# A change to a kernel

A Trainium2 kernel in raw Bass. Each change is traced through the code before it is run; then its result is given, and at the end why.

## The inputs

The reference program's inputs, by name, type and shape:

~~~text
x: float32 [3125, 256]
src: int32 [50000]
dst: int32 [50000]
edge_attr_64: float32 [50000, 64]
L0_gnn_W1: float32 [64, 256]
L0_gnn_b1: float32 [256]
L0_gnn_W2: float32 [256, 256]
L0_gnn_b2: float32 [256]
L0_gnn_U1: float32 [512, 256]
L0_gnn_c1: float32 [256]
L0_gnn_U2: float32 [256, 256]
L0_gnn_c2: float32 [256]
L0_mix_wq: float32 [256, 256]
L0_mix_wk: float32 [256, 256]
L0_mix_wv: float32 [256, 256]
L0_mix_wo: float32 [256, 256]
L0_mix_bo: float32 [256]
L0_mix_ln_k_g: float32 [64]
L0_mix_ln_k_b: float32 [64]
L0_mix_ln_v_g: float32 [64]
L0_mix_ln_v_b: float32 [64]
L0_ffn_gate_w: float32 [256, 16]
L0_ffn_gate_b: float32 [16]
L0_ffn_w1: float32 [16, 256, 512]
L0_ffn_w2: float32 [16, 256, 512]
L0_ffn_w3: float32 [16, 512, 256]
~~~

## The kernel

This version passes the check below. Parts that the changes do not touch are left out, as marked.

~~~python
import concourse.bass as bass
import concourse.mybir as mybir
from contextlib import ExitStack
f32 = mybir.dt.float32
f32r = mybir.dt.float32r
bf16 = mybir.dt.bfloat16
i32 = mybir.dt.int32
ALU = mybir.AluOpType
ACT = mybir.ActivationFunctionType
X = mybir.AxisListType.X
P = 128
N, D, E, RB = 3125, 256, 50000, 64
DC = D // P
# ... lines 14 to 25 left out
HEADS, HD = 4, 64
# ... lines 27 to 72 left out
def gps_layer(nc, x_d, src_d, dst_d, first_d, rbf_d, W1_d, b1_d, W2_d, b2_d, U1_d, c1_d, U2_d, c2_d,
# ... lines 74 to 78 left out
    with ctx:
# ... lines 80 to 85 left out
        before = sb("before", [P, P])
# ... lines 87 to 100 left out
        wkv = sb("wkv", [P, DC, 2 * D])
# ... lines 102 to 116 left out
        v_p = sb("v_p", [P, DC * 8])
        M = wkv[:, :, 0:D]
# ... lines 119 to 199 left out
        tB = [marks(mem, at, (b - a) * 2 * NS).rearrange("p (n v w) -> p n v w", v=2, w=NS)
              for (mem, at), a, b in zip(((flat3(U1), 0), (flat3(h1f), 0), (flat3(wkv), 0), (big, EV + 4608)),
# ... lines 202 to 226 left out
        s_wkv = sem("wkv_in")
        s_cen = sem("wkv_centred")
# ... lines 229 to 235 left out
        s_dve = sem("vector_steps")
        s_wsum = sem("wkv_heads_summed")
# ... lines 238 to 330 left out
        def _(sp):
            def row(ap, n, parts=P):
                return ap.rearrange("(a n) -> a n", a=1).to_broadcast([parts, n])
# ... lines 334 to 338 left out
            sp.dma_start(basei[:, :], first_d.to_broadcast([P, NG])).then_inc(s_edge, 16)
            sp.dma_start(srcs[:, :], src_d).then_inc(s_src, 16)
            params = [
# ... lines 342 to 345 left out
                (kgb[:, 0, 0:HD], row(kg_d, HD)), (kgb[:, 0, HD:P], row(kg_d, HD)),
                (kgb[:, 1, 0:HD], row(kb_d, HD)), (kgb[:, 1, HD:P], row(kb_d, HD)),
                (vgb[0:HD, 0:1], vg_d.rearrange("(n a) -> n a", a=1)),
                (vgb[HD:P, 0:1], vg_d.rearrange("(n a) -> n a", a=1)),
                (vgb[0:HD, 1:2], vb_d.rearrange("(n a) -> n a", a=1)),
                (vgb[HD:P, 1:2], vb_d.rearrange("(n a) -> n a", a=1)),
# ... lines 352 to 372 left out
            def store_xn2(t):
                sp.wait_ge(s_xn2, t + 1)
                sp.dma_start(xn2_d[t * P:(t + 1) * P, 0:D], xn[t % XN2B]).then_inc(s_xn2st[t % XN2B], 16)
            for v in range(NB):
                for t in range(*XN2AT.get(v, (0, 0))):
                    store_xn2(t)
                for t0, end in CHUNKS:
                    if (end - 1) // 2 == v:
                        sp.wait_ge(s_x1, v + 3)
                        full = min(end, NT - 1)
                        sp.dma_start(out_d[t0 * P:full * P, :].rearrange("(t p) d -> p t d", p=P), x[:, t0:full, :])\
                            .then_inc(s_acc, 16)
                        if end == NT:
                            sp.dma_start(out_d[full * P:N, :], x[0:LAST, full, :]).then_inc(s_acc, 16)
            for t in range(*CHUNKS[-1]):
                store_xn2(t)
            sp.wait_ge(s_wt, 1)
            sp.dma_start(xn2_d[:, D:XW].rearrange("(t p) k -> p t k", p=P), wts).then_inc(s_wst, 16)
            sp.wait_ge(s_texp, 1)
            def load_w(i, p, first=False):
                e = sp.value_load(texp[0:1, ds(i, 1)], min_val=0, max_val=NX - 1)
                for r in range(3):
                    if not first:
                        sp.wait_ge(s_wlo[r], i - 1)
                    if r < 2:
                        for m, w_d in enumerate((w1_d, w2_d)):
                            sp.dma_start(wst[r][p][:, 2 * m:2 * m + 2, :],
                                         w_d[ds(e, 1), :, r * SB:(r + 1) * SB].rearrange("e (c p) h -> p (e c) h", p=P))\
                                .then_inc(s_win[r][p], 16)
                    else:
                        sp.dma_start(wst[r][p], w3_d[ds(e, 1), :, :].rearrange("e (c p) h -> p (e c) h", p=P))\
                            .then_inc(s_win[r][p], 16)
            load_w(0, 0, True)
            load_w(1, 1, True)
            sp.wait_ge(s_texp, 2)
            end = last_pair(sp, lastp)
            with sp.Fori(1, CAPB // 2) as j:
                with sp.If(end > j - 1):
                    load_w(j * 2, 0)
                    load_w(j * 2 + 1, 1)
            for p in range(2):
                sp.wait_ge(s_yst[p], 32 * end + 32)
            sp.sem_inc(s_out, 1)
            sp.wait_ge(s_out, 1)
        @block.gpsimd
        def _(pool):
            made = [0]
            def link(ins):
                made[0] += 1
                ins.then_inc(s_pc, 1)
                pool.wait_ge(s_pc, made[0])
            pool.memset(x[:, NT - 1, :], 0.0).then_inc(s_xpad, 1)
            link(pool.memset(ident[:, :], 0.0))
            link(pool.affine_select(out=ident[:, :], in_=ident[:, :], compare_op=ALU.not_equal, fill=1.0,
                                    base=0, pattern=[[-1, P]], channel_multiplier=1))
            link(pool.memset(ones[:, :], 1.0))
            link(pool.affine_select(out=before[:, :], in_=ones[:, :], compare_op=ALU.is_gt, fill=0.0,
                                    base=0, pattern=[[1, P]], channel_multiplier=-1))
            link(pool.iota(iota[:, :], [[1, FW]], base=0, channel_multiplier=0,
                           allow_small_or_imprecise_dtypes=True))
            link(pool.iota(tile_of[:, :, :], [[1, NT], [0, 2]], base=0, channel_multiplier=0,
                           allow_small_or_imprecise_dtypes=True))
            link(pool.iota(row_of[:, :], [[1, 2]], base=1, channel_multiplier=2,
                           allow_small_or_imprecise_dtypes=True))
            link(pool.affine_select(out=valid[:, :], in_=ones[:, 0:1], compare_op=ALU.is_gt, fill=0.0,
                                    base=LAST, pattern=[[0, 1]], channel_multiplier=-1))
            for p in range(2):
                link(pool.memset(khs[p][:, :, P:P + 2], 1.0))
            link(pool.iota(spare[:, :], [[0, CAPB], [P, SB // P]], base=NP, channel_multiplier=1,
                           allow_small_or_imprecise_dtypes=True))
            pool.sem_inc(s_const, 1)
            def low(halves, of):
                return pool.tensor_tensor(halves[1], of, halves[0].bitcast(f32), ALU.subtract)
            def add_biases(t):
                pool.wait_ge(s_xn, t + 1)
                pool.tensor_tensor(x[:, t, :], x[:, t, :], cb[:, 0, :], ALU.add).then_inc(s_xcb, 1)
            def scale_v(t):
                pool.wait_ge(s_kvr, t + 1)
                pool.wait_ge(s_khp, t + 1)
                pool.tensor_tensor(vhs[t % 2].rearrange("p (h d) -> p h d", d=HD),
# ... lines 453 to 464 stand in the diff
                pool.tensor_copy(dstf[:, :], dsti)
                link(pool.tensor_copy(basef[:, :], basei[:, :]))
                link(pool.tensor_scalar(basef[:, :], basef[:, :], 0.0, float(AW - W), ALU.max, ALU.min))
                pool.tensor_copy(basei[:, :], basef[:, :])
                link(pool.tensor_tensor(g(rel[:, :]), g(dstf[:, :]),
                                        basef[:, :].unsqueeze(2).to_broadcast([P, NG, ET]), ALU.subtract))
                pool.tensor_scalar(cover, rel[:, :], 0.0, None, ALU.is_ge)
                link(pool.tensor_scalar(below, rel[:, :], float(W), None, ALU.is_lt))
                link(pool.tensor_tensor(cover, cover, below, ALU.mult))
            def edges_left():
                link(pool.tensor_scalar(dstf[:, :], dstf[:, :], 1.0, None, ALU.add))
                link(pool.tensor_tensor(cover, dstf[:, :], cover, ALU.mult))
                link(pool.tensor_tensor(dstf[:, :], dstf[:, :], cover, ALU.subtract))
                link(pool.tensor_scalar(dstf[:, :], dstf[:, :], -1.0, None, ALU.add))
# ... lines 479 to 485 stand in the diff
            edges_left()
            for t in range(NT):
                scale_v(t)
                add_biases(t)
            for p in range(XB):
                pool.wait_ge(s_xnst[p], 16 * ((NT + XB - 1 - p) // XB))
            pool.wait_ge(s_src, 16)
            def edges(n0):
                for i in range(NG):
                    pool.wait_ge(s_msg, n0 + max(i + 1, HB))
                    if type(n0) is not int:
                        pool.sem_inc(s_turn, 1)
                    for s in range(ET):
                        col = i * ET + s
                        pool.indirect_dma_start(hg[i % HB][:, s, :], None, xn_d[:, :],
                                                bass.IndirectOffsetOnAxis(srcs[:, col:col + 1], 0))\
                            .then_inc(s_hg[i % HB], 16)
            pool.wait_ge(s_kh, NT)
            pool.wait_ge(s_flag, 1)
            left = pool.value_load(flag[0:1, 0:1], min_val=0, max_val=E)
            edges(0)
            with pool.If(left > 0):
                with pool.Fori(0, NW) as w:
                    edges((w + 1) * NG)
            def node_low(v, q, n=2):
                for k, (halves, src) in enumerate(((xns[q], xnT), (ags[q], agg))):
                    pool.wait_ge(s_nhi, v * 2 + k + 1)
                    last = low([h[:, :, 0:n * P] for h in halves], src[:, :, ds(v * 2 * P, n * P)])
                last.then_inc(s_nlo, 1)
            def silu_low(v, q, n=2):
                pool.wait_ge(s_shi, v + 1)
                low([h[:, :, 0:n * P] for h in sts[q]], sst[q][:, :, 0:n * P]).then_inc(s_slo, 1)
            pool.sem_inc(s_slo, 2)
            for k in range(2):
                for q in range(2):
                    pool.wait_ge(s_nhi, 2 * k + q + 1)
                    low((xns, ags)[k][q], (xnT, agg)[k][:, :, q * 2 * P:(q + 1) * 2 * P])\
                        .then_inc((s_nxl, s_nlo)[k], 1)
            silu_low(0, 0)
            node_low(2, 0)
            with pool.Fori(0, NB // 2 - 2) as j:
                silu_low(j * 2 + 1, 1)
                node_low(j * 2 + 3, 1)
                silu_low(j * 2 + 2, 0)
                node_low(j * 2 + 4, 0)
            silu_low(NB - 4, 1)
            node_low(NB - 2, 1)
            silu_low(NB - 3, 0)
            node_low(NB - 1, 0, 1)
            silu_low(NB - 2, 1)
            silu_low(NB - 1, 0, 1)
            for p in range(XN2B):
                pool.wait_ge(s_xn2st[p], 16 * ((NT + XN2B - 1 - p) // XN2B))
            pool.wait_ge(s_wst, 16)
            pool.wait_ge(s_tabi, 1)
            def gather_slots(i, p):
                pool.wait_ge(s_xsp, i + 1)
                pool.wait_ge(s_wsl, i + 1)
                if type(i) is int and i < 4:
                    at = tab[:, 2 * i:2 * i + 2]
                    pool.sem_inc(s_sidx, 1)
                else:
                    at = idx[p][:, 0:2]
                    pool.tensor_copy(at, tab[:, ds(i * 2, 2)]).then_inc(s_sidx, 1)
                    pool.wait_ge(s_tabi, 1)
                    pool.wait_ge(s_sidx, i + 1)
                for s in range(2):
                    pool.indirect_dma_start(xs[p][:, s, :], None, xn2_d[:, :],
                                            bass.IndirectOffsetOnAxis(at[:, s:s + 1], 0)).then_inc(s_xs[p], 16)
            def scatter_slots(i, jp, p):
                pool.wait_ge(s_tabi, 2)
                pool.tensor_copy(idx[p][:, 2:4], dest[:, ds(i * 2, 2)]).then_inc(s_didx, 1)
                pool.wait_ge(s_tabi, 2)
                pool.wait_ge(s_y, i + 3)
                if not (type(i) is int and i == 0):
                    pool.wait_ge(s_yst[1 - p], (jp + p) * 32)
                pool.wait_ge(s_didx, i + 3)
                pool.sem_inc(s_turn, 1)
                for s in range(2):
                    pool.indirect_dma_start(out_d[:, :], bass.IndirectOffsetOnAxis(idx[p][:, 2 + s:3 + s], 0),
                                            ys[p][:, s, :], None, bounds_check=N - 1, oob_is_err=False,
                                            compute_op=ALU.add).then_inc(s_yst[p], 16)
            pool.sem_inc(s_didx, 2)
            for i in range(4):
                gather_slots(i, i % 2)
            pool.wait_ge(s_texp, 2)
            end = last_pair(pool, lastp)
            pool.wait_ge(s_acc, 16 * (len(CHUNKS) + 1))
            gather_slots(4, 0)
            scatter_slots(0, 0, 0)
            gather_slots(5, 1)
            scatter_slots(1, 0, 1)
            with pool.Fori(3, CAPB // 2) as j:
                with pool.If(end > j - 1):
                    gather_slots(j * 2, 0)
                    scatter_slots(j * 2 - 4, j - 2, 0)
                    gather_slots(j * 2 + 1, 1)
                    scatter_slots(j * 2 - 3, j - 2, 1)
            for k in range(2):
                scatter_slots(end * 2 - 2 + 2 * k, end - 1 + k, 0)
                scatter_slots(end * 2 - 1 + 2 * k, end - 1 + k, 1)
        @block.scalar
        def _(act):
            def row(ap, n, parts=P):
                return ap.rearrange("(a n) -> a n", a=1).to_broadcast([parts, n])
            act.dma_start(wkv[:, :, :], wkvT_d.rearrange("(c p) n -> p c n", p=P)).then_inc(s_wkv, 16)
            act.dma_start(cb[:, 0, :], row(c2_d, D)).then_inc(s_cb, 16)
            act.dma_start(cb[:, 1, :], row(bo_d, D)).then_inc(s_cb, 16)
            act.sem_inc(s_kvd, 2)
            def copy_xt(t):
                act.wait_ge(s_tp, t + 3)
                act.copy(xnT[:, :, t * P:(t + 1) * P], ps[:, t % 2, 0:D].rearrange("p (c q) -> p c q", c=DC))\
                    .then_inc(s_xt, 1)
            def drain_kv(t):
                act.wait_ge(s_kv, t + 3)
                act.copy(kvc[:, t, :], ps[:, 2 + t % 2, :])
                act.wait_ge(s_sq, t + 1)
                act.activation(sq[t % 2], ps[:, 2 + t % 2, :], ACT.Square, scale=1.0 / 8).then_inc(s_kvd, 1)
            def clear(u):
                a, b = u * 2 * D, min((u + 1) * 2 * D, EV)
                if a >= EV:
                    return
                act.wait_ge(s_kh, u + 1)
                act.wait_ge(s_vh, u + 1)
# ... lines 610 to 615 stand in the diff
                if t + 2 < NT:
                    copy_xt(t + 2)
                drain_kv(t)
                if t > KLAG:
                    clear(t - KLAG - 1)
            act.wait_ge(s_par, 16 * NPAR)
            for dst, src in ((W1s[0], W1[:, :]), (W2s[0], W2[:, :, :])):
                act.copy(dst, src).then_inc(s_whi, 1)
            act.sem_inc(s_silu, 4)
            act.wait_ge(s_sq, NT + 2)
            def edges(n0, h0):
                def rbf_high(i, j, p):
                    act.wait_ge(s_rbf[p], (h0 + j + 1) * 16)
                    act.wait_ge(s_w1, (n0 + i) * 2 + 2)
                    act.copy(rbs[p], rbf[p][:, :]).then_inc(s_rhi, 1)
                def silu(i, p):
                    act.wait_ge(s_hlo, n0 + i + 1)
                    for m in range(DC):
                        act.wait_ge(s_w1, (n0 + i) * 2 + 5 + m)
                        act.activation(h1f[:, m, :], ps[:, m, :], ACT.Silu, bias=b1[:, m:m + 1]).then_inc(s_silu, 1)
                    act.wait_ge(s_w2, (n0 + i) * 2 + 2)
                    act.wait_ge(s_silu, (n0 + i) * 2 + 6)
                    act.copy(h1s[p][0], h1f[:, :, :]).then_inc(s_hhi, 1)
                def tanh(i, p):
                    act.wait_ge(s_zb, (n0 + i) * 2 + 6)
                    act.activation(th[p], th[p], ACT.Tanh, scale=0.5).then_inc(s_th, 1)
                rbf_high(0, 0, 0)
                rbf_high(1, 0, 1)
                silu(0, 0)
                rbf_high(2, 1, 0)
                silu(1, 1)
                rbf_high(3, 1, 1)
                def pair(j):
                    silu(j * 2 + 2, 0)
                    tanh(j * 2, 0)
                    rbf_high(j * 2 + 4, j + 2, 0)
                    silu(j * 2 + 3, 1)
                    tanh(j * 2 + 1, 1)
                    rbf_high(j * 2 + 5, j + 2, 1)
                def pair_cast(j):
                    pair(j)
                    if type(n0) is int and 6 <= j < 9:
                        act.wait_ge(s_mv, 3)
                        dst, src = ((U1s[0], U1[:, :, :]), (UMs[0][:, 0:DC, :], U2[:, :, :]),
                                    (UMs[0][:, DC:2 * DC, :], M))[j - 6]
                        act.copy(dst, src).then_inc(s_uhi, 1)
                steps(act, n0, 0, NG // 2 - 2, pair_cast)
                silu(NG - 2, 0)
                tanh(NG - 4, 0)
                silu(NG - 1, 1)
                tanh(NG - 3, 1)
                tanh(NG - 2, 0)
                tanh(NG - 1, 1)
            act.wait_ge(s_flag, 1)
            left = act.value_load(flag[0:1, 0:1], min_val=0, max_val=E)
            edges(0, 0)
            with act.If(left > 0):
                with act.Fori(0, NW) as w:
                    edges((w + 1) * NG, (w + 1) * (NG // 2))
            act.sem_inc(s_us, 2)
            def node_high(v, q, n=2, parts=(0, 1)):
                act.wait_ge(s_ux, v + 1)
                for k in parts:
                    act.copy((xns, ags)[k][q][0][:, :, 0:n * P], (xnT, agg)[k][:, :, ds(v * 2 * P, n * P)])\
                        .then_inc(s_nhi, 1)
            def u1_silu(v, q, n=2):
                act.wait_ge(s_u1, v + 1)
                act.wait_ge(s_slo, v + 1)
                for m in range(DC):
                    last = act.activation(sst[q][:, m, 0:n * P], ps[:, q, m * 2 * P:m * 2 * P + n * P], ACT.Silu,
                                          bias=c1[:, m:m + 1])
                last.then_inc(s_us, 1)
                act.wait_ge(s_us, v + 3)
                act.wait_ge(s_uo, v + 1)
                act.copy(sts[q][0][:, :, 0:n * P], sst[q][:, :, 0:n * P]).then_inc(s_shi, 1)
            def copy_xt2(t, i, bank):
                act.wait_ge(s_tp2, t + 3)
                if i < 2:
                    act.wait_ge(s_lg, NT - 2 if t == NT - 1 else t + 1)
                act.copy(xt2[i], ps[:, bank, 0:D].rearrange("p (c q) -> p c q", c=DC)).then_inc(s_xt2, 1)
# ... lines 696 to 698 left out
            def xn2(t):
# ... lines 700 to 703 left out
                act.activation(xn[t % XN2B], x[:, t, :], ACT.Identity, scale=rstd[:, t:t + 1], bias=nmr[:, t:t + 1])                    .then_inc(s_xn2, 1)
# ... lines 705 to 814 left out
                with act.If(end > j):
                    block_steps(j * 2, j, 0, j)
                    block_steps(j * 2 + 1, j, 1, j + 1)
            block_steps(end * 2, end, 0, end)
            block_steps(end * 2 + 1, end, 1, end + 1, last=True)
            copy_y(end * 2 + 1, end, 1)
        @block.vector
        def _(dve):
            made = [0]
            def link(ins):
                made[0] = made[0] + 1
                ins.then_inc(s_dve, 1)
                dve.wait_ge(s_dve, made[0])
            def rsqrt(y, v, a, b):
                link(dve.tensor_scalar(a.bitcast(i32), v.bitcast(i32), 1, None, ALU.arith_shift_right))
                link(dve.tensor_scalar(y.bitcast(i32), a.bitcast(i32), -1.0, MAGIC, ALU.mult, ALU.add))
                for _ in range(3):
                    link(dve.tensor_tensor(a, y, y, ALU.mult))
                    link(dve.scalar_tensor_tensor(b, a, -0.5, v, ALU.mult, ALU.mult))
                    link(dve.scalar_tensor_tensor(y, b, 1.5, y, ALU.add, ALU.mult))
            def layer_stats(t, n):
                q = slice(t, t + n)
                v = v_c[:, 0:n]
                link(dve.tensor_scalar(v, mv[:, q, 1], EPS, None, ALU.add))
                rsqrt(rstd[:, q], v, v_a[:, 0:n], v_b[:, 0:n])
            def stats(t):
                return dve.bn_stats(st6[:, t, :], x[:, t, :])
            def moments(t):
                return dve.bn_aggr(mv[:, t, :], st6[:, t, :])
            def make_xn(t, nb, ready, stored, used):
                if t >= nb:
                    dve.wait_ge(stored[t % nb], t // nb * 16)
                    dve.wait_ge(used, t - nb + 3)
                dve.tensor_scalar(xn[t % nb], x[:, t, :], mv[:, t, 0:1], rstd[:, t:t + 1],
                                  ALU.subtract, ALU.mult).then_inc(ready, 1)
            def sum_sq(t, p):
                dve.wait_ge(s_kvd, t + 3)
                dve.tensor_reduce(ssq[:, t * 8:t * 8 + 8], sq[p].rearrange("p (h d) -> p h d", d=HD), X, ALU.add)\
                    .then_inc(s_sq, 1)
            def kv_batch(k):
                a, b = KVCUT[k], KVCUT[k + 1]
                return a, b, kvr[:, a * 8:b * 8], r_v[:, 0:(b - a) * 8], r_u[:, 0:(b - a) * 8], r_w[:, 0:(b - a) * 8]
            def kv_seed(k):
                a, b, y, v, u, w = kv_batch(k)
                dve.wait_ge(s_sq, b + 2)
                link(dve.tensor_scalar(v, ssq[:, a * 8:b * 8], EPS, None, ALU.add))
                link(dve.tensor_scalar(u.bitcast(i32), v.bitcast(i32), 1, None, ALU.arith_shift_right))
                link(dve.tensor_scalar(y.bitcast(i32), u.bitcast(i32), -1.0, MAGIC, ALU.mult, ALU.add))
            def kv_step(k, i):
                a, b, y, v, u, w = kv_batch(k)
                link(dve.tensor_tensor(u, y, y, ALU.mult))
                link(dve.scalar_tensor_tensor(w, u, -0.5, v, ALU.mult, ALU.mult))
                link(dve.scalar_tensor_tensor(y, w, 1.5, y, ALU.add, ALU.mult))
                if i == 2:
                    dve.sem_inc(s_kvr, b - a)
            def scale_k(t, p):
                dve.wait_ge(s_kvr, t + 1)
                dve.wait_ge(s_khp, t + 1)
                dve.tensor_tensor(khs[p][:, :, 0:P].rearrange("p j (h d) -> p j h d", d=HD),
                                  kvc[:, t, 0:D].rearrange("p (j h d) -> p j h d", j=2, d=HD),
                                  kvr[:, t * 8:t * 8 + 4].rearrange("p (j h) -> p j h", j=2).unsqueeze(3)
                                  .to_broadcast([P, 2, 2, HD]), ALU.mult).then_inc(s_kh, 1)
            def rbf_low(n0, i, p):
                dve.wait_ge(s_rhi, n0 + i + 1)
                q = slice(RB, P)
                dve.tensor_tensor(rbs[p][q, :], rbf[p][q, :], rbs[p][q, :].bitcast(f32), ALU.subtract)\
                    .then_inc(s_rlo, 1)
            def h1_low(n0, i, p):
                dve.wait_ge(s_hhi, n0 + i + 1)
                dve.tensor_tensor(h1s[p][1], h1f[:, :, :], h1s[p][0].bitcast(f32), ALU.subtract).then_inc(s_hlo, 1)
            dve.sem_inc(s_sq, 2)
            dve.sem_inc(s_rlo, 2)
            dve.sem_inc(s_hlo, 1)
            dve.sem_inc(s_zb, 4)
            dve.sem_inc(s_msg, HB)
            dve.sem_inc(s_agg, 2)
            dve.wait_ge(s_const, 1)
            def get_x(t):
                if t in XCUT:
                    dve.wait_ge(s_x[XCUT.index(t)], 16)
# ... lines 895 to 904 stand in the diff
            layer_stats(0, 4)
            for t in range(3):
                make_xn(t, XB, s_xn, s_xnst, s_tp)
            def weights_low():
                dve.wait_ge(s_whi, 2)
                dve.tensor_tensor(W1s[1], W1[:, :], W1s[0].bitcast(f32), ALU.subtract)
                dve.tensor_tensor(W2s[1], W2[:, :, :], W2s[0].bitcast(f32), ALU.subtract).then_inc(s_wlow, 1)
            def rows(a, b):
                for u in range(a, b):
                    last = get_x(u)
                link(last)
                for u in range(a, b):
                    last = moments(u)
                link(last)
            for t in range(NT + KLAG):
                if t + 3 < NT:
                    if t + 3 == 4:
                        layer_stats(4, 6)
                    if t + 3 == 10:
                        layer_stats(10, NT - 10)
                    make_xn(t + 3, XB, s_xn, s_xnst, s_tp)
                if t == 0:
                    rows(4, 10)
                if 2 <= t < NT + 2:
                    sum_sq(t - 2, t % 2)
                if t >= 5 and t - 1 in KVCUT:
                    kv_seed(KVCUT.index(t - 1) - 1)
                for i in range(3):
                    if t - 1 - i in KVCUT[1:]:
                        kv_step(KVCUT.index(t - 1 - i) - 1, i)
                if t >= KLAG:
                    scale_k(t - KLAG, (t - KLAG) % 2)
                if 1 <= t < 7:
                    rows(10 + 5 * (t - 1) // 2, 10 + 5 * t // 2)
                if t == 14:
                    dve.wait_ge(s_left, 1)
                    dve.tensor_reduce(left_p[:, :], cover, X, ALU.add).then_inc(s_cov, 1)
                if t == 19:
                    dve.wait_ge(s_cov, 2)
                    dve.tensor_copy(flag[:, :], ps[:, 7, 0:1]).then_inc(s_flag, 1)
                if t == NT + 3:
                    weights_low()
                if t == NT + 5:
                    rbf_low(0, 0, 0)
                    rbf_low(0, 1, 1)
            h1_low(0, 0, 0)
            def mix_kv():
                dve.wait_ge(s_kh, NT)
                dve.wait_ge(s_vh, NT)
                link(dve.memset(kvt, 0.0))
                dve.wait_ge(s_mx, 1)
                both = lambda ap: ap.unsqueeze(1).to_broadcast([P, DC, P])
                dve.tensor_copy(kv_s, ps[:, 4:6, P:P + 1].rearrange("p c n -> p (c n)"))
                dve.tensor_tensor(kv_t, ps[:, 4:6, 0:P], both(kgb[:, 0, :]), ALU.mult)
                link(dve.tensor_tensor(kv_r, ps[:, 6, 0:D].rearrange("p (c n) -> p c n", c=DC), both(kgb[:, 0, :]), ALU.mult))
                for c in range(DC):
                    dve.scalar_tensor_tensor(kv_t[:, c, :], kgb[:, 1, :], kv_s[:, c:c + 1], kv_t[:, c, :], ALU.mult, ALU.add)
                link(dve.scalar_tensor_tensor(kv_r, both(kgb[:, 1, :]), float(N), kv_r, ALU.mult, ALU.add))
                link(dve.tensor_scalar(kv_t, kv_t, vgb[:, 0:1], None, ALU.mult))
                for c in range(DC):
                    for h in range(2):
                        q = slice(h * HD, (h + 1) * HD)
                        last = dve.scalar_tensor_tensor(kvt[q, c, q], kv_r[q, c, q], vgb[q, 1:2], kv_t[q, c, q],
                                                        ALU.mult, ALU.add)
                link(last)
                dve.sem_inc(s_mv, 1)
            def mix_a1():
                dve.wait_ge(s_mx, 2)
                link(dve.tensor_copy(A1, ps[:, 4, :].rearrange("p (c n) -> p c n", c=DC)))
                dve.sem_inc(s_mv, 1)
            def mix_m():
                dve.wait_ge(s_mx, 3)
                link(dve.tensor_scalar(M, ps[:, 5, :].rearrange("p (c n) -> p c n", c=DC), 1.0 / N, None, ALU.mult))
                for c in range(DC):
                    q = slice(c * P, (c + 1) * P)
                    link(dve.tensor_tensor(M[:, c, q], M[:, c, q], ident[:, :], ALU.add))
                dve.sem_inc(s_mv, 1)
                dve.wait_ge(s_aggz, 1)
            def update_low(k):
                dve.wait_ge(s_uhi, (1, 1, 2, 3)[k])
# ... lines 985 to 988 left out
                dve.tensor_tensor(halves[1], of, halves[0].bitcast(f32), ALU.subtract).then_inc(s_ulo, 1)
            def edges(n0, w0, w_n, base, rel_t, mix=(nothing, nothing, nothing)):
                def bias(i, p):
                    dve.wait_ge(s_w2, (n0 + i) * 2 + 6)
                    dve.tensor_tensor(th[p].rearrange("p (b s) d -> p b (s d)", b=2), ps[:, 2 + 4 * p:4 + 4 * p, :],
                                      b2bc[:, :, :].rearrange("p s d -> p (s d)").unsqueeze(1)
                                      .to_broadcast([P, 2, 2 * D]), ALU.add).then_inc(s_zb, 2)
                def onehot(i, p):
                    dve.wait_ge(s_sc, n0 + i + 1)
                    dve.tensor_tensor(oh[p][:, :, 0:w_n], iota[:, 0:w_n].unsqueeze(1).to_broadcast([P, ET, w_n]),
                                      rel_t[:, ds(i * ET, ET)].unsqueeze(2).to_broadcast([P, ET, w_n]), ALU.is_equal)
# ... lines 1000 to 1013 left out
                def step(i, h, p, before=3, after=3):
                    bias(i, p)
# ... lines 1016 to 1053 left out
            with dve.If(left > 0):
                with dve.Fori(0, NW) as w:
                    edges((w + 1) * NG, w + 1, FW, lambda i: w * FW, dstf)
                    dve.tensor_scalar(dstf[:, :], dstf[:, :], float(FW), None, ALU.subtract).then_inc(s_cov, 1)
# ... lines 1058 to 1066 left out
            def top(a, b, k):
                q, n = slice(a, b), b - a
                shape = [P, n, NX]
                io = iota[:, 0:NX].unsqueeze(1).to_broadcast(shape)
                eq = t_a[:, 0:n, :]
                if k == 0:
                    dve.wait_ge(s_lgc, b + 2)
                    link(dve.tensor_tensor(lg[:, q, :], lg[:, q, :], gb[:, :].unsqueeze(1).to_broadcast(shape), ALU.add))
# ... lines 1075 to 1077 left out
                link(dve.tensor_reduce(m, lg[:, q, :], X, ALU.max))
                link(dve.tensor_tensor(eq, lg[:, q, :], m.unsqueeze(2).to_broadcast(shape), ALU.is_equal))
                link(dve.scalar_tensor_tensor(eq, eq, -float(NX), io, ALU.mult, ALU.add))
                link(dve.tensor_reduce(v_a[:, 0:n], eq, X, ALU.min))
                link(dve.tensor_tensor(ohk[:, q, k, :], eq, v_a[:, 0:n].unsqueeze(2).to_broadcast(shape), ALU.is_equal))
# ... lines 1083 to 1098 left out
            def picked(r):
# ... lines 1100 to 1104 left out
                link(dve.tensor_tensor(t_b[:, a:b, :, :], ohk[:, a:b, :, :],
                                       of.unsqueeze(2).to_broadcast([P, n, 2, NX]), ALU.mult))
                dve.sem_inc(s_rk, 1)
            def ranks(r):
                a, b = RCUT[r], RCUT[r + 1]
                link(dve.tensor_reduce(hsel[:, a:b, :], t_b[:, a:b, :, :], X, ALU.add))
# ... lines 1111 to 1113 left out
            def low_marks(c):
                a, b = TCUT[c], TCUT[c + 1]
                shape = [P, b - a, P]
                for k in range(2):
                    last = dve.tensor_tensor(tA[k][:, a:b, :], iota[:, 0:P].unsqueeze(1).to_broadcast(shape),
                                             slo[:, a:b, k].unsqueeze(2).to_broadcast(shape), ALU.is_equal)
# ... lines 1120 to 1161 left out
            link(dve.tensor_tensor(exw[:, :], tops[:, 1, :], tops[:, 0, :], ALU.subtract))
# ... lines 1163 to 1173 left out
            link(dve.tensor_tensor(off, cend, c_e, ALU.subtract))
            def experts(a, b):
                shape = [P, b - a, NX]
                link(dve.tensor_tensor(tcmp[:, a:b, :], cend.unsqueeze(1).to_broadcast(shape),
                                       iota[:, a:b].unsqueeze(2).to_broadcast(shape), ALU.is_le))
                link(dve.tensor_reduce(texp_f[:, a:b], tcmp[:, a:b, :], X, ALU.add))
                link(dve.tensor_scalar(texp[:, a:b], texp_f[:, a:b], float(NX - 1), None, ALU.min))
                dve.sem_inc(s_texp, 1)
            def places(a, b):
                n = 2 * (b - a)
                each = lambda ap: ap[:, a:b, :, :].rearrange("p t k e -> p (t k) e")
                link(dve.tensor_tensor(each(t_b), each(ohk), off.unsqueeze(1).to_broadcast([P, n, NX]), ALU.mult))
                link(dve.tensor_reduce(hsel[:, a:b, :], t_b[:, a:b, :, :], X, ALU.add))
                link(dve.scalar_tensor_tensor(hif[:, a:b, :], hsel[:, a:b, :], float(SB // P), shi[:, a:b, :],
                                              ALU.mult, ALU.add))
            def over(ap, c, shape):
                return ap[:, TCUT[c]:TCUT[c + 1], :].rearrange("p t k -> p (t k)").unsqueeze(2).to_broadcast(shape)
            def high_marks(c):
                shape = [P, 2 * (TCUT[c + 1] - TCUT[c]), NS]
                link(dve.tensor_tensor(tE[c], iota[:, 0:NS].unsqueeze(1).to_broadcast(shape), over(hif, c, shape),
# ... lines 1194 to 1228 left out
            def w_low(r, i, p, to=None):
                halves = ws[r if to is None else to]
                dve.wait_ge(s_wh[r], i + 1)
                dve.tensor_tensor(halves[1], wst[r][p], halves[0].bitcast(f32), ALU.subtract).then_inc(s_wlo[r], 1)
            def slots_low(i, p):
                dve.wait_ge(s_xhi, i + 1)
                dve.tensor_tensor(xTs[p][1], ps[:, 7, :].rearrange("p (c q) -> p c q", c=DC),
                                  xTs[p][0].bitcast(f32), ALU.subtract).then_inc(s_xlo, 1)
            def slot_weights(i, p):
# ... lines 1238 to 1240 left out
                dve.tensor_reduce(wslot[:, ds(i * 2, 2)], w_own, X, ALU.add).then_inc(s_wsl, 1)
# ... lines 1242 to 1246 left out
            def hidden_low(i, p, q):
                dve.wait_ge(s_hdh, i * 2 + q + 1)
                h = slice(2 * q, 2 * q + 2)
                dve.tensor_tensor(hids[p][1][:, h, :], hidf[q], hids[p][0][:, h, :].bitcast(f32), ALU.subtract)\
# ... lines 1251 to 1264 left out
            link(dve.tensor_tensor(row, row, spare[:, :], ALU.subtract))
# ... lines 1266 to 1280 left out
        def _(pe):
# ... lines 1282 to 1295 left out
            def project(t):
                pe.wait_ge(s_xt, t + 1)
                pe.wait_ge(s_kvd, t + 1)
                for c in range(DC):
                    last = mm(ps[:, 2 + t % 2, :], xnT[:, c, t * P:(t + 1) * P], wkv[:, c, :],
# ... lines 1301 to 1312 left out
            pe.wait_ge(s_cen, 1)
# ... lines 1314 to 1603 left out
~~~

## The check

Each version is built for the chip and then run in the instruction-level simulator with its race detector on. The run must end, and the outputs must be finite and agree with the reference within bounds. A version can fail by a data race, a semaphore race, a deadlock, NaN or inf, wrong values, a read of memory that it has not written, or a refusal by the build. The simulator fills memory that was never written with NaN and refuses most reads of bytes that still belong to an earlier tile.

## Change 1, to the kernel above

~~~diff
--- before.py
+++ after.py
@@ -453,12 +453,6 @@
                                    kvc[:, t, D:2 * D].rearrange("p (h d) -> p h d", d=HD),
                                    kvr[:, t * 8 + 4:t * 8 + 8].unsqueeze(2).to_broadcast([P, 4, HD]), ALU.mult)\
                     .then_inc(s_vh, 1)
-            def centre_wkv():
-                pool.wait_ge(s_wsum, 1)
-                heads = wkv[:, :, :].rearrange("p c (h d) -> p (c h) d", d=HD)
-                link(pool.tensor_scalar(v_p[:, :], v_p[:, :], 1.0 / HD, None, ALU.mult))
-                pool.tensor_tensor(heads, heads, v_p[:, :].unsqueeze(2).to_broadcast([P, DC * 8, HD]), ALU.subtract)\
-                    .then_inc(s_cen, 1)
             def edge_tables():
                 pool.wait_ge(s_edge, 32)
                 g = lambda ap: ap.rearrange("p (g s) -> p g s", s=ET)
@@ -479,7 +473,6 @@
                 pool.tensor_scalar(cover, dstf[:, :], 0.0, None, ALU.is_ge)
                 link(pool.tensor_scalar(below, dstf[:, :], float(N), None, ALU.is_lt))
                 pool.tensor_tensor(cover, cover, below, ALU.mult).then_inc(s_left, 1)
-            centre_wkv()
             pool.wait_ge(s_cb, 32)
             link(pool.tensor_tensor(cb[:, 0, :], cb[:, 0, :], cb[:, 1, :], ALU.add))
             edge_tables()
@@ -610,6 +603,14 @@
                 last = act.copy(big[:, a:b], before[:, 0:1].to_broadcast([P, b - a]))
                 if b == EV:
                     last.then_inc(s_aggz, 1)
+            def centre_wkv():
+                act.wait_ge(s_wsum, 1)
+                for c in range(DC):
+                    for h in range(8):
+                        head = wkv[:, c, h * HD:(h + 1) * HD]
+                        last = act.activation(head, head, ACT.Identity, bias=v_p[:, c * 8 + h:c * 8 + h + 1])
+                last.then_inc(s_cen, 1)
+            centre_wkv()
             copy_xt(0)
             copy_xt(1)
             for t in range(NT):
@@ -895,10 +896,11 @@
                 return stats(t)
             for t in range(4):
                 last = get_x(t)
+            link(last)
             dve.wait_ge(s_wkv, 16)
-            dve.tensor_reduce(v_p[:, :], wkv[:, :, :].rearrange("p c (h d) -> p (c h) d", d=HD), X, ALU.add)\
-                .then_inc(s_wsum, 1)
-            link(last)
+            link(dve.tensor_reduce(v_p[:, :], wkv[:, :, :].rearrange("p c (h d) -> p (c h) d", d=HD), X, ALU.add))
+            link(dve.tensor_scalar(v_p[:, :], v_p[:, :], -1.0 / HD, None, ALU.mult))
+            dve.sem_inc(s_wsum, 1)
             for t in range(4):
                 last = moments(t)
             link(last)
~~~

### Trace

1. The diff, hunk by hunk.
 - Hunk 1 deletes the GpSimd `centre_wkv()`: its wait on `s_wsum`, the 1/HD scaling of `v_p`, the in-place subtract on `wkv`, and the increment of `s_cen`.
 - Hunk 2 deletes its call before `pool.wait_ge(s_cb, 32)`.
 - Hunk 3 adds a ScalarE `centre_wkv()`: wait `s_wsum >= 1`, 16 in-place `Identity` activations on `wkv` with a bias from `v_p`, `s_cen` on the last, called before `copy_xt(0)`.
 - Hunk 4, VectorE: `link(last)` moves up before the `s_wkv` wait; the `v_p` reduce is linked; a linked scale by `-1.0 / HD` is new; `s_wsum` is raised by `dve.sem_inc`.

2. Arithmetic. Old: v = sum, v *= 1/64, `wkv -= v`. New: v = sum, v *= -1/64, then `act.activation(head, head, ACT.Identity, bias=v_p[...])`. The Trainium skill's ScalarE page gives func(scale * in + bias), and no scale is passed, so the result is in + (-mean). The sign is right.

3. Indices. `wkv` is `[P, DC, 2 * D]` = [128, 2, 512], HD = 64, so 8 heads per c. The reduce view `"p c (h d) -> p (c h) d"` puts head (c, h) in column c*8 + h. First trip c=0, h=0: columns 0:64, bias column 0. Middle c=0, h=7: columns 448:512, bias column 7. Then c=1, h=0: columns 0:64 of chunk 1, bias column 8. Last c=1, h=7: 448:512, bias column 15. `v_p` is `[P, DC * 8]`, 16 columns, so every slice lies inside and all 16 heads are covered exactly once.

4. Operands. Each `head` is a [128, 64] SBUF slice, read and written by ScalarE at the same addresses; the bias is [128, 1] in SBUF. `ACT.Identity` with a per-partition bias already appears in `xn2`. The output names the same tensor as the old subtract's output, so the dtype of what the matmul reads is unchanged. The VectorE scale is an ordinary in-place `tensor_scalar` with one tensor input. All are legal.

5. Could ScalarE read `v_p` before the scaling has landed? The reduce is wrapped in `link`, which increments `s_dve` on the instruction and waits for the new count. The scale is also in `link`. Only after that second wait does `dve.sem_inc(s_wsum, 1)` run. A sequencer increment alone would not signal completion, as the PSUM page warns about a nop; here the wait on the engine-attached increment precedes it. So `s_wsum` = 1 means both instructions have completed. The read-after-write from reduce to scale on VectorE, for which that engine's page demands a semaphore, is covered by the first `link`.

6. Could ScalarE overwrite `wkv` while the reduce or the load still touches it? The load increments `s_wkv` by 16, VectorE does `dve.wait_ge(s_wkv, 16)` before the reduce, and the reduce is complete before `s_wsum`. ScalarE's writes follow both through that chain.

7. Could the matmul see an uncentred head, since only the sixteenth activation raises `s_cen`? The activations stand on one queue, and the skill says ScalarE's queue is strict FIFO; the increment fires on completion of the last instruction. The kernel uses the same form where `u1_silu` increments on its last activation only. PE does `pe.wait_ge(s_cen, 1)` before the printed later part; where the first `project` call sits is in left-out lines. The semaphore's value and meaning are unaltered, still one increment to 1.

8. Does the new ScalarE wait make a cycle? ScalarE issues the `wkv` and `cb` loads and `act.sem_inc(s_kvd, 2)` before `centre_wkv()`. `s_wsum` needs VectorE to get through `s_const`, `s_x` for the first tiles and `s_wkv`. `s_const` is raised by GpSimd after its constants, with no wait on ScalarE. The `x` loads are on left-out lines; VectorE already waited for tiles 0..3 before the reduce. VectorE's seeds of `s_sq` and others come earlier and need nothing. Nothing on that path waits for `copy_xt`, `drain_kv` or `s_cen`. PE transposes of tile 0 need `make_xn(0)`, after `s_wsum` on VectorE, and `copy_xt(0)` follows centring on ScalarE. If PE blocks at `s_cen`, ScalarE reaches it without PE. No cycle appears.

9. The counters. VectorE `link` keeps `made`, incremented at trace time: the moved call and the two new ones each add one in program order, and the waits use the running total, so counts and waits agree. `link(last)` now attaches to the fourth `bn_stats` and waits before `s_wkv`; the `moments` still follow it. On GpSimd one `link` vanished with its increment, so `s_pc` remains in step. `s_wsum` has a single increment and a single printed wait.

10. What did the removed GpSimd wait order? It placed `edge_tables()` behind the reduce. The printed code there waits on `s_cb` 32 for `cb` and `s_edge` 32 for its inputs. The cover and below views are defined in left-out lines; before `s_wsum` VectorE does only statistics of x into `st6`, and the reduce. `add_biases` still waits `s_xn`, which is raised after the statistics were linked, and `scale_v` waits `s_kvr` and `s_khp`. No printed access relied on the lost wait.

11. Later owners of the bytes. `M = wkv[:, :, 0:D]` is written in `mix_m` after `dve.wait_ge(s_mx, 3)`, and the `tB` marks reuse `wkv` later still. The ScalarE writes precede `s_cen`, which PE waits for. Besides, `mix_m` comes after `mix_kv`, which waits for `s_kh` NT, a count that depends on `s_kvd` increments issued by ScalarE after the centring. That orders the new writer before VectorE's overwrite.

12. Weighing. No fault is found: coverage, sign, producer completion and the counts all hold. The riskiest new access is ScalarE reading `v_p` and rewriting `wkv` in place, closed by the two `link` waits ahead of `dve.sem_inc(s_wsum, 1)`; what remains open is only the left-out aliasing of GpSimd's tables. The forecast is a pass.

Verdict before the run: it passes the check (chance of passing: 90 in 100).

### Result

The version passed the check.

## Why change 1 passed

A near version failed with a data race:

~~~text
RaceCondition: Single-core race (core 0)
READ(v_p) without proper synchronization with prior op WRITE(v_p) which is DVE instruction #5, but this READ is only synchronized with DVE instructions through #4.
Prior Instruction I-6475 : DVE TensorReduce wait:S[wkv_in]>=16 out=[dt.float32@v_p_set:[[16, 128], [1, 16]]] in=[dt.float32@wkv_set:[[1024, 128], [64, 16], [1, 64]]] op=AluOpType.add axis=AxisListType.X  update:S[vector_steps]++1
[cut]
~~~

From that version to this one:

~~~diff
--- before.py
+++ after.py
@@ -897,9 +897,9 @@
             for t in range(4):
                 last = get_x(t)
+            link(last)
             dve.wait_ge(s_wkv, 16)
             link(dve.tensor_reduce(v_p[:, :], wkv[:, :, :].rearrange("p c (h d) -> p (c h) d", d=HD), X, ALU.add))
             link(dve.tensor_scalar(v_p[:, :], v_p[:, :], -1.0 / HD, None, ALU.mult))
             dve.sem_inc(s_wsum, 1)
-            link(last)
             for t in range(4):
                 last = moments(t)
~~~

The delicate place is the three `link` calls on VectorE before `dve.sem_inc(s_wsum, 1)`. `link` fixes its count when the kernel is written out: it adds one to `made`, hangs the increment on the instruction given, and waits for the new total. The total proves completion only if increments come in the same order as the calls.

Here `link(last)` comes first. The fourth `bn_stats` carries count 1, the reduce 2, the scale 3; the scale is issued after 2, and `s_wsum` rises after 3.

In the near version `link(last)` came third, yet `last` is the earlier `bn_stats`. Its increment could satisfy the reduce's wait for 1 while the reduce still wrote `v_p`. The message agrees: the write is DVE instruction #5, the `TensorReduce` updating `vector_steps`, and the READ is synchronized only through #4, the fourth `bn_stats`. The reader is cut off; likely it is the linked scale. The wait for 2 was short in the same way before `s_wsum`.

The deciding rule comes from the code's counter and the Trainium skill's VectorE page: a same-engine read-after-write on VectorE needs a semaphore wait that covers the write, or an explicit drain. In the kernel before the change no instruction of VectorE read `v_p` there; `s_wsum` hung on the reduce itself.

The trace in hindsight. The forecast was right. Steps 5 and 9 decided it: the two linked `v_p` instructions complete before `s_wsum`, and the moved call and the two new ones count in program order. Step 9 did not say that the position of `link(last)` is what makes those counts valid; the near version shows it. No step's conclusion is false, but step 7 speaks of a "printed later part" on PE, while every line after `pe.wait_ge(s_cen, 1)` is left out. Step 10 rested partly on left-out definitions of `cover` and `below`, and step 11 on the unprinted place where the mix functions are called. The pass settles, for the simulator's check, the open doubt about aliasing of GpSimd's tables; nothing about the chip was run.

To carry over. When a helper that counts increments at trace time is called on a saved instruction, check that the calls come in the issue order of the instructions they tag; otherwise an earlier instruction's increment meets a later one's wait.
